# A change to a kernel

A Trainium2 kernel in raw Bass. Each change is traced through the code before it is run; then its result is given, and at the end why.

## The inputs

The reference program's inputs, by name, type and shape:

~~~text
L0_attn_x: float32 [4, 2048, 256]
L0_attn_w_qkv: float32 [768, 256]
L0_attn_w_out: float32 [256, 256]
L0_ffn_w_router: float32 [8, 256]
L0_ffn_w_gate: float32 [512, 256]
L0_ffn_w_down: float32 [8, 256, 512]
L0_c: float32 [4, 256]
L0_wmod: float32 [256, 1536]
~~~

## The kernel

This version passes the check below. Parts that the changes do not touch are left out, as marked.

~~~python
from contextlib import ExitStack
import concourse.bass as bass
from concourse import mybir
F32 = mybir.dt.float32
BF16 = mybir.dt.bfloat16
F32R = mybir.dt.float32r
I32 = mybir.dt.int32
ALU = mybir.AluOpType
ACT = mybir.ActivationFunctionType
AX_X = mybir.AxisListType.X
P = 128
D = 256
DC = D // P
# ... lines 14 to 20 left out
BATCH = 4
SEQ = 2048
TOK = BATCH * SEQ
TILES = TOK // P
GT = 4
# ... lines 26 to 31 stand in the diff
CAP = 1280
SLOTS = E * CAP
ROW = D + 4 + D
BW = 256
BS = CAP // BW
# ... lines 37 to 40 left out
def adaln_block(nc, x, wqkv, wo, wr, wg, wd, c, wmod, out, xe, mod_rows):
    with ExitStack() as ctx:
        def sb(name, shape, dt=F32):
            return ctx.enter_context(nc.sbuf_tensor(name, shape, dt))
# ... lines 45 to 48 left out
        X = sb("X", [P, TILES, D])
        QT = sb("QT", [P, 2, DC, GW])
        QM = sb("QM", [P, 2, 2, DC, P])
        KT = sb("KT", [P, 2, DC, GW])
        VA = sb("VA", [P, 2, GT, H, SW])
        hT = sb("hT", [P, 2, DC, GW], F32R)
        N1 = sb("N1", [P, GT, D])
        N2 = sb("N2", [P, GT, D])
        Hrow = sb("Hrow", [P, 2, GT, ROW])
        h2T = sb("h2T", [P, DC, GW])
        EX = sb("EX", [P, 2, GW])
# ... lines 60 to 66 left out
        w_qkv = sb("w_qkv", [P, 2, DC, 3 * D], F32R)
        w_o = sb("w_o", [P, DC, D])
        w_r = sb("w_r", [P, DC, 32])
        lgT = sb("lgT", [P, P])
        w_g = sb("w_g", [P, 2, DC, F], F32R)
        cT = sb("cT", [P, DC, BATCH])
# ... lines 73 to 79 stand in the diff
        before = sb("before", [P, P], BF16)
        ones = sb("ones", [P, P], BF16)
        headmask = sb("headmask", [P, DC * 2, SW])
        pairmask = sb("pairmask", [P, GT])
        parity = sb("parity", [P, 2])
# ... lines 85 to 105 left out
        lg = sb("lg", [P, GT, E])
# ... lines 107 to 117 left out
        pick = sb("pick", [P, 2, GT, E])
# ... lines 119 to 125 left out
        with ExitStack() as attention:
            Sm = attention.enter_context(nc.sbuf_tensor("Sm", [P, 2, H, P], F32))
# ... lines 128 to 131 left out
        Smf = Sm[:].rearrange("p a h i -> p (a h i)")
        def Smh(tp):
            return Sm[:, tp].rearrange("p h i -> p (h i)")[:, 0:H * CH].rearrange("p (r m i) -> p r m i", r=4, i=CH)
        tmp, sgn = (KT[0:BATCH, 1, i, :].rearrange("p (k d) -> p k d", k=2) for i in range(2))
        wmod_sb = Smf[:, 0:DC * 6 * D].rearrange("p (a n) -> p a n", a=DC)
        KTf = KT[:].rearrange("p a c n -> p (a c n)")
        QTf = QT[:].rearrange("p a c n -> p (a c n)")
        EXf = EX[:].rearrange("p a n -> p (a n)")
        Hf = Hrow[:].rearrange("p a t r -> p (a t r)")
        w_qkv_raw = Hf[:, 0:DC * 3 * D].rearrange("p (c n) -> p c n", c=DC)
        mod12 = Hf[0:BATCH, 2048:2048 + 4 * D].rearrange("p (k d) -> p k d", k=4)
        w_g_raw = h2T[:]
        hT_raw = N1[:].rearrange("p t d -> p (t d)").rearrange("p (c n) -> p c n", c=DC)
        VAf = VA[:].rearrange("p a t h w -> p (a t h w)")
        hid_raw = [VAf[:, i * 1024:(i + 1) * 1024].rearrange("p (f n) -> p f n", f=FC) for i in range(2)]
        qs_flat = QS[:].rearrange("p a f n -> p (a f n)")
        wq_flat = w_qkv[:].rearrange("p k c n -> p (k c n)")
        hid = [[a[:, k * 1024:(k + 1) * 1024].rearrange("p (f n) -> p f n", f=FC) for k in range(2)]
               for a in (qs_flat, hT[:].rearrange("p a c n -> p (a c n)"))]
        WD_raw = [N1[:], h2T[:].rearrange("p c n -> p (c n)").rearrange("p (f n) -> p f n", f=FC)]
        WD = [[wq_flat[:, k * 1024:(k + 1) * 1024].rearrange("p (f n) -> p f n", f=FC) for k in range(2)],
              [wq_flat[:, 2048:3072].rearrange("p (f n) -> p f n", f=FC), w_d_lo[:]]]
        Xr = [Hrow[:, i // 2, (i % 2) * 2:(i % 2) * 2 + 2, :] for i in range(4)]
        Xr.append(QTf[:, 0:2 * ROW].rearrange("p (a r) -> p a r", a=2))
# ... lines 156 to 161 left out
        PM = ctx.enter_context(nc.psum_tensor("PM", [P, 2, 512], F32))
        PJ, MD = [PJ0[:], PM[:, 0, :]], PM[:, 1, :]
# ... lines 164 to 168 left out
        lg_ps = PJ[1][:, P:2 * P].rearrange("p (t w) -> p t w", t=GT)
# ... lines 170 to 189 left out
        gb_in = [sem("gb_in0"), sem("gb_in1")]
        mb_in = sem("mb_in")
# ... lines 192 to 197 left out
        n1_ready = sem("n1_ready")
        pj_full = sem("pj_full")
        pj_read = sem("pj_read")
        phi_done = sem("phi_done")
        w_hi = sem("w_hi")
        w_lo = sem("w_lo")
        h_raw = sem("h_raw")
        h_hi = sem("h_hi")
        h_lo = sem("h_lo")
# ... lines 207 to 212 left out
        state_read = sem("state_read")
# ... lines 214 to 233 left out
        h2t_done = sem("h2t_done")
# ... lines 235 to 237 left out
        lgt_full = sem("lgt_full")
        lgt_done = sem("lgt_done")
        lg_full = sem("lg_full")
# ... lines 241 to 249 left out
        sent = [sem("sent0"), sem("sent1")]
# ... lines 251 to 265 left out
        stored = sem("stored")
        N_CONST = 14
        block = ctx.enter_context(nc.Block())
        def at_least(eng, s, n):
            if not (isinstance(n, int) and n <= 0):
                eng.wait_ge(s, n)
# ... lines 272 to 276 left out
        def tile_ok(n):
            return 0 <= n < TILES
        def routing(n):
            late = {TILES - 3: "pick", TILES - 2: "place", TILES - 1: "pick", TILES: "place"}
            if n in late:
                return GROUPS - 3 + (n - TILES + 3) // 2, late[n]
            return n // 4 - 2, ("columns", "first", "second", "place")[n % 4]
        def group_ok(n):
# ... lines 285 to 290 stand in the diff
        def _(sp):
            xg = x.rearrange("(g t p) d -> g p t d", t=GT, p=P)
            sp.dma_start(X[:, 0:GT, :], xg[0]).then_inc(x_in[0], 16)
            sp.wait_ge(x_in[0], 16)
            sp.dma_start(wmod_sb[:, :, 2 * D:6 * D], wmod[:, :, 2 * D:6 * D]).then_inc(wm_in[1], 16)
            sp.dma_start(X[:, GT:2 * GT, :], xg[1]).then_inc(x_in[1], 16)
            sp.wait_ge(wr_zero, 1)
            for dst, src in ((w_o[:], wo), (w_r[:, :, 0:E], wr), (w_g_raw, wg)):
                sp.dma_start(dst, src).then_inc(w_in, 16)
            sp.wait_ge(gate_fix, 5)
            sp.dma_start(mod_rows, mod12.rearrange("p k d -> p (k d)")).then_inc(mb_in, 16)
            for k in range(2):
                sp.wait_ge(x_in[k], 16)
# ... lines 304 to 331 stand in the diff
                    sp.wait_ge(wd_lo, ep * 2 + k - 1)
                sp.dma_start(WD_raw[k].rearrange("p f n -> p (f n)"),
                             wd[bass.ds((ep * 2 + k) * P, P), :]).then_inc(wd_in[k], 16)
            sp.wait_ge(h2t_done, 2 * GROUPS + 2)
            load_wd(0, 0, 0)
            for k in range(2):
                sp.wait_ge(sent[k], 128 * (GROUPS // 2))
            sp.wait_ge(av_done, TILES)
            sp.wait_ge(route, NR * GROUPS)
            def load_rows(ep, s, n):
                S = ep * (2 * BS) + s
                if n >= BS:
                    sp.wait_ge(ys_done, 2 * (S - BS) + 2)
                sp.dma_start(Xr[s % BS],
                             xe[bass.ds(S * BW, BW), :].rearrange("(a p) r -> p a r", p=P)
# ... lines 347 to 356 left out
        def _(pool):
            pool.memset(w_r[:], 0.0).then_inc(wr_zero, 1)
            pool.memset(erow[:], 0.0).then_inc(fills, 1)
            pool.memset(ident[:], 1.0).then_inc(fills, 1)
# ... lines 361 to 378 left out
            pool.affine_select(out=ident[:], in_=ident[:], pattern=[[-1, P]], compare_op=ALU.is_equal, fill=0.0,
# ... lines 380 to 391 left out
            def slot_(it, j, n):
                T = it * 8 + j
                G = it * 2 + j // 4
                gn, q, gp, tp = n // 4, j % 4, (j // 4) % 2, j % 2
# ... lines 396 to 402 stand in the diff
                        pool.wait_ge(rows_out, 2 * (g - GROUPS + 2) + 2)
                    pool.tensor_tensor(idle[:, 5:6], mhalf[:, 0:1], mhalf[:, 0:1], ALU.add).then_inc(rested, 1)
                    if g == 0:
                        pool.wait_ge(init_out, 16)
                if leaving and q == 0 and gn < GROUPS:
                    departure(gn - 3)
                def number(g):
                    pool.iota(Hrow[:, g % 2, :, D + 2:D + 3].rearrange("p t o -> p (t o)"), [[P, GT]], base=g * GW,
                              channel_multiplier=1, allow_small_or_imprecise_dtypes=True).then_inc(numbered, 1)
                def modulate():
                    hp = 1 - gp
                    if gn == 1 and q == 2:
                        pool.wait_ge(mb_in, 32)
                    b = (gn - 1) // 4
                    if gn >= 3 and q == 2:
                        pool.wait_ge(sent[hp], 128 * ((it - 1) if gp == 0 else it))
# ... lines 419 to 422 left out
                    for t in (2 * q - 4, 2 * q - 3):
                        pool.tensor_tensor(Hrow[:, hp, t, 0:D], N2[:, t, :],
# ... lines 425 to 434 left out
                def send_row(t, k, par=1 - gp):
                    pool.indirect_dma_start(
                        xe, bass.IndirectOffsetOnAxis(sloti[:, par, k, t:t + 1], 0), Hrow[:, par, t, :], None,
                        bounds_check=last_slot, oob_is_err=False).then_inc(sent[par], 16)
# ... lines 439 to 449 left out
                if n == TILES - 1:
# ... lines 451 to 456 left out
                    pool.wait_ge(sent[0], 128 * (GROUPS // 2 - 1))
# ... lines 458 to 464 left out
                if n == TILES:
# ... lines 466 to 472 left out
                    pool.wait_ge(sent[1], 128 * (GROUPS // 2 - 1))
# ... lines 474 to 478 left out
                if q == 0 and group_ok(gn + 1) and gn >= 0:
                    for cidx in range(DC):
                        pool.wait_ge(h_hi, 2 * (G + 1) + cidx + 1)
                        pool.tensor_tensor(hT[:, 1, cidx, :], hT_raw[:, cidx, :], hT[:, 0, cidx, :].bitcast(F32),
                                           ALU.subtract).then_inc(h_lo, 1)
# ... lines 484 to 506 left out
                if tile_ok(n - 1) and n % TPB == 1:
                    if n == 1:
                        pool.wait_ge(w_in, 48)
                        pool.wait_ge(mb_in, 32)
                    at_least(pool, op_full, T - 1)
                    pool.tensor_tensor(w_og[:], w_o[:], MB[:, n // TPB:n // TPB + 1, 0, :]
                                       .to_broadcast([P, DC, D]), ALU.mult).then_inc(w_og_done, 1)
# ... lines 514 to 541 left out
            pool.wait_ge(stored, 16 * GROUPS)
# ... lines 543 to 552 left out
        def _(act):
# ... lines 554 to 558 left out
            def early(j):
                if j == 3:
                    act.wait_ge(mod_mm, 1)
                    act.activation(saca[:, 0:DC, :], MA[:, 0:DC * BATCH].rearrange("p (a b) -> p a b", a=DC),
                                   ACT.Copy).then_inc(mod_ev, 1)
                    act.activation(saca[:, DC:2 * DC, :],
                                   MA[:, DC * BATCH:2 * DC * BATCH].rearrange("p (a b) -> p a b", a=DC),
                                   ACT.Copy, bias=1.0).then_inc(mod_ev, 1)
                    act.wait_ge(mod_ev, 2)
                if j == 9:
                    act.wait_ge(w_in, 48)
                    act.activation(w_g[:, 0], w_g_raw, ACT.Copy).then_inc(w_hi, 1)
                if j == 11:
                    act.wait_ge(consts, N_CONST)
                    act.dma_start(xe[:, 0:D + 4].rearrange("(p n) r -> p n r", p=P),
# ... lines 574 to 582 stand in the diff
                act.wait_ge(h_raw, 2 * N + cidx + 1)
                act.activation(hT[:, 0, cidx, :], hT_raw[:, cidx, :], ACT.Copy).then_inc(h_hi, 1)
            def stage1_qk(G, m, npar, n_next):
                N = G + 1
                act.wait_ge(pj_full, 8 * N + m + 3)
                if n_next >= 1 or m >= 2:
# ... lines 589 to 595 stand in the diff
                act.activation(dst, X[:, xt, :], ACT.Identity,
                               scale=rs[:, t:t + 1], bias=nb[:, t:t + 1]).then_inc(s_ready, 1)
            def ln2_norm(G, gn):
                act.wait_ge(rstd2, G)
                if gn >= 2:
                    act.wait_ge(h2_scaled, 4 * (G - 1))
                for t in range(GT):
                    normalise(N2[:, t, :], t, (G - 1) * GT + t, rs2, nb2, n2_ready)
            def last_norm(t):
                act.wait_ge(rstd2, GROUPS - 1 + (1 if t < GT - 1 else 2))
                act.wait_ge(h_lo, 2 * GROUPS)
                normalise(N1[:, t, :], t, (GROUPS - 1) * GT + t, rs2, nb2, n2_ready)
            def columns_scaled(cidx, cols, full):
                act.wait_ge(h2t_full, full)
                act.wait_ge(col2_done, 1)
                act.activation(h2T[:, cidx, cols], PJ[cidx][:, cols], ACT.Identity,
                               scale=saca2[:, DC + cidx:DC + cidx + 1],
                               bias=saca2[:, cidx:cidx + 1]).then_inc(h2t_done, 1)
            def rows_kept(g, half):
                late = g - GROUPS + 2
                act.wait_ge(sent[g % 2], 128 * (GROUPS // 2 - 1))
                act.wait_ge(back_full, 2 * late + half + 1)
                act.activation(Hrow[:, g % 2, 2 * half:2 * half + 2, 0:D],
                               PJ[half * late][:].rearrange("p (t d) -> p t d", t=2), ACT.Copy).then_inc(rows_out, 1)
            def weights(g):
# ... lines 621 to 623 left out
                if g >= 2:
                    act.wait_ge(sent[g % 2], 128 * (g // 2))
                act.activation(Hrow[:, g % 2, :, D + 3:D + 4], rk[:, 0, :].unsqueeze(2), ACT.Copy,
                               scale=-1.0, bias=float(E)).then_inc(gexp, 1)
            def last_group():
                columns_and_keys(TILES)
                for t in range(GT - 1):
                    last_norm(t)
                act.wait_ge(lgt_full, GROUPS - 1)
                act.wait_ge(back_full, 2)
                for cidx in range(DC):
                    columns_scaled(cidx, slice(0, 3 * P), 2 * (GROUPS - 1) + cidx + 1)
                last_norm(3)
                for cidx in range(DC):
                    columns_scaled(cidx, slice(3 * P, 4 * P), 2 * GROUPS + cidx + 1)
                for half in range(2):
                    rows_kept(GROUPS - 1, half)
                weights(GROUPS - 1)
            def ln1_norm(G, gl):
                L = G + 2
                act.wait_ge(rstd1, L + 1)
                if gl >= 1:
# ... lines 646 to 651 stand in the diff
            def next_tile_queries(n):
                q1, g1 = (n + 1) % 4, (n + 1) // 4
                act.wait_ge(phi_done, 4 * g1 + 4)
                if n >= 1:
                    act.wait_ge(sc_full, n)
                for odd in range(2):
                    act.activation(QM[:, (n + 1) % 2, odd], QT[:, g1 % 2, :, q1 * P:(q1 + 1) * P], ACT.Copy,
                                   scale=parity[:, odd:odd + 1]).then_inc(q_masked, 1)
            def columns_and_keys(n):
                c0, c1 = (0 if tile_ok(n - 1) else D), (2 * D if tile_ok(n + 1) else D)
                act.wait_ge(ak_full, n + 2)
                at_least(act, op_full, n - 1)
                at_least(act, state_full, n + 1 if tile_ok(n) else n)
                act.activation(AK[:, c0:c1], MD[:, c0:c1], ACT.Copy).then_inc(ak_done, 1)
            def stage1_v(G, u, npar, n_next):
                N = G + 1
                act.wait_ge(pj_full, 8 * N + u + 7)
                if n_next >= 2:
                    act.wait_ge(av_done, 4 * (N - 1))
                act.activation(VA[:, npar, 2 * u:2 * u + 2, :, 0:DH],
                               PJ[u][:].rearrange("p (t h e) -> p t h e", t=2, h=H),
                               ACT.Copy).then_inc(pj_read, 1)
            def slot_(it, j, n):
                T, G = n, n // 4
                gn, q, gp = n // 4, n % 4, (n // 4) % 2
                npar, nx = 1 - gp, n // 4 + 1
                if n >= TILES:
                    if n == TILES:
                        last_group()
                    return
# ... lines 682 to 691 stand in the diff
                        act.wait_ge(h2t_full, 2 * g + cidx + 1)
                        if g >= 1:
                            act.wait_ge(lg_full, g)
                        act.activation(h2T[:, cidx, :], PJ[cidx][:], ACT.Copy).then_inc(h2t_done, 1)
                if n == -1:
                    next_tile_queries(n)
                if stage1:
                    if q == 1:
                        stage1_qk(G, 0, npar, nx)
                    elif q == 2:
# ... lines 702 to 711 stand in the diff
                        columns_scaled(cidx, slice(0, GW), 2 * (GROUPS - 2) + cidx + 1)
                if n == TILES - 1:
                    rows_kept(GROUPS - 2, 0)
                if tile_ok(n) and tile_ok(n + 1) and q == 0:
                    next_tile_queries(n)
                if tile_ok(n):
                    act.wait_ge(av_done, T + 1)
# ... lines 719 to 724 stand in the diff
                        stage1_hi(G, cidx)
                if tile_ok(n) and tile_ok(n + 1) and q != 0:
                    next_tile_queries(n)
                if group_ok(gn - 1) and q == 1:
# ... lines 729 to 731 left out
                if q == 3 and group_ok(gn + 2):
                    ln1_norm(G, gn + 2)
                if stage1:
                    if q == 1:
                        stage1_qk(G, 1, npar, nx)
                    elif q == 2:
                        stage1_qk(G, 3, npar, nx)
                    elif q == 3:
                        stage1_v(G, 1, npar, nx)
                if routed and (step == "second" or step == "pick"):
# ... lines 742 to 744 left out
            def hidden(ep, s, n):
                S = ep * (2 * BS) + s
                for hh in range(2):
# ... lines 748 to 755 left out
                    act.activation(hid[s % 2][0][:, f, :], hid_raw[s % 2][:, f, :], ACT.Copy).then_inc(hid_hi, 1)
            def slots_hi(ep, s, n):
# ... lines 758 to 761 left out
                act.activation(XT[s % 2][:, 0].rearrange("p c n -> p (c n)"), PJ[s % 2][:],
                               ACT.Copy).then_inc(xt_hi, 1)
            def down_hi(ep, k, n):
# ... lines 765 to 767 left out
                act.activation(WD[k][0], WD_raw[k], ACT.Copy).then_inc(wd_hi, 1)
# ... lines 769 to 788 left out
        def _(dve):
            dve.memset(VA[:], 1.0).then_inc(dve_setup, 1)
            def early(j):
                if j == 0:
# ... lines 793 to 797 left out
                    for cc in range(DC):
                        dve.tensor_copy(headmask[:, 2 * cc:2 * cc + 2, :],
                                        parity[:].unsqueeze(2).to_broadcast([P, 2, SW])).then_inc(dve_setup, 1)
                    dve.scalar_tensor_tensor(tri64[:], tri[:, 0:CH], tri[:, CH - 1:CH], tri[:, CH:P], ALU.subtract,
                                             ALU.add).then_inc(dve_setup, 1)
                if j == 2:
                    dve.wait_ge(wq_in, 16)
                    dve.wait_ge(rstd1, 1)
                    dve.tensor_copy(w_qkv[:, 0], w_qkv_raw).then_inc(w_hi, 1)
                    dve.wait_ge(w_hi, 1)
                    dve.tensor_tensor(w_qkv[:, 1], w_qkv_raw, w_qkv[:, 0].bitcast(F32), ALU.subtract).then_inc(w_lo, 1)
                if j == 4:
                    for cidx in range(DC):
                        dve.wait_ge(h_hi, cidx + 1)
                        dve.tensor_tensor(hT[:, 1, cidx, :], hT_raw[:, cidx, :], hT[:, 0, cidx, :].bitcast(F32),
                                          ALU.subtract).then_inc(h_lo, 1)
# ... lines 814 to 838 left out
            def normalise_heads(T, first, second):
                on = MD.rearrange("p (h w) -> p h w", h=H)
                dve.wait_ge(on_full, T + 1)
                dve.tensor_scalar(den[:].unsqueeze(2), on[:, :, DH:DH + 1], DEN_EPS, None, ALU.max).then_inc(den_done, 1)
# ... lines 843 to 848 left out
                dve.tensor_tensor(An[:], on[:, :, 0:DH], rden[:].unsqueeze(2).to_broadcast([P, H, DH]),
# ... lines 850 to 852 left out
            def state(n, first, second):
# ... lines 854 to 857 left out
                at_least(dve, sbd_half, t)
                at_least(dve, sbd_done, t)
                dve.tensor_tensor(Snew[:], PM[:, :, 0:DC * 2 * SW].rearrange("p k (h w) -> p k h w", h=DC * 2),
                                  headmask[:].unsqueeze(1).to_broadcast([P, 2, DC * 2, SW]), ALU.mult
                                  ).then_inc(state_read, 1)
                first()
                dve.wait_ge(state_read, t + 1)
                dve.tensor_tensor(state_at(2 * t + 1), state_at(2 * t), Snew[:, 0], ALU.add).then_inc(sbd_half, 1)
                second()
                dve.wait_ge(sbd_half, t + 1)
                if (t + 1) % TPB == 0:
                    dve.memset(state_at(2 * t + 2), 0.0).then_inc(sbd_done, 1)
                else:
# ... lines 871 to 877 stand in the diff
                for t in range(GT):
                    dve.bn_aggr(mv[:, t, :], st[:, t, :]).then_inc(s_ag, 1)
                dve.wait_ge(s_ag, 4 * count)
                dve.tensor_scalar(nm[:].unsqueeze(2), mv[:, :, 0:1], -1.0, None, ALU.mult)
                dve.tensor_scalar(vp[:].unsqueeze(2), mv[:, :, 1:2], LN_EPS, None, ALU.add).then_inc(s_vp, 1)
            def ln1_stats(G, gp):
                L = G + 2
                dve.wait_ge(x_in[gp], 16 * (L // 2 + 1))
                for t in range(GT):
                    dve.bn_stats(st1[:, t, :], X[:, L * GT + t, :]).then_inc(bn1, 1)
            revb = rev[:].unsqueeze(1).to_broadcast([P, GT, E])
            def wide(a):
                return a.unsqueeze(2).to_broadcast([P, GT, E])
            def done(ins):
                ins.then_inc(route, 1)
            def choose(g, k):
                of = lg[:]
                if k > 0:
                    dve.wait_ge(route, NR * g + k)
                elif g == GROUPS - 1:
                    dve.wait_ge(lgt_full, GROUPS)
# ... lines 899 to 928 left out
            def place(g, k):
# ... lines 930 to 953 left out
                elif k == 4:
                    if g >= 2:
                        dve.wait_ge(sent[pg], 128 * (g // 2))
# ... lines 957 to 973 left out
            def row_stats(T):
                dve.wait_ge(x1_done, T + 1)
                dve.bn_stats(st2[:, T % GT, :], X[:, T, :]).then_inc(bn2, 1)
            def last_deviations(t0, t1, part, between):
# ... lines 978 to 985 left out
                dve.tensor_scalar(vp2[:, ts].unsqueeze(2), mv2[:, ts, 1:2], LN_EPS, None, ALU.add).then_inc(vpe2, 1)
# ... lines 987 to 996 left out
            def slot_(it, j, n):
                T, G = n, n // 4
                gn, q, gp = n // 4, n % 4, (n // 4) % 2
                npar = 1 - gp
                stage1 = group_ok(gn + 1)
                small = [0]
                g, step = routing(n)
                routed = group_ok(g)
# ... lines 1005 to 1072 left out
            def slot_meta(ep, s, n):
                S, par = ep * (2 * BS) + s, s % 2
                t = bs[par]
                first, other, wa, wb, w = (t[:, 2 * i:2 * i + 2].unsqueeze(2) for i in range(5))
# ... lines 1077 to 1079 left out
                dve.tensor_scalar(first, row[:, :, D + 3:D + 4], eno, None, ALU.is_equal).then_inc(meta, 1)
                if n >= 2:
                    dve.wait_ge(y_sent[par], 32 * (ep * BS + s // 2))
                dve.tensor_copy(desti[par][:].unsqueeze(2), row[:, :, D + 2:D + 3]).then_inc(meta, 1)
                dve.wait_ge(meta, 5 * S + 1)
                dve.tensor_scalar(other, first, -1.0, 1.0, ALU.mult, ALU.add).then_inc(meta, 1)
# ... lines 1086 to 1116 left out
        def _(pe):
            mm = pe.matmul
# ... lines 1119 to 1144 left out
            def scores(T):
# ... lines 1146 to 1149 left out
                at_least(pe, ot_done, T)
                for cc in range(DC):
                    for k in range(2):
                        for r in range(4):
                            rows = slice(32 * r, 32 * r + 32)
                            last = mm(SCW[part(k), r, cc * P:(cc + 1) * P],
                                      KT[rows, gp, cc, q * P + CH * k:q * P + CH * k + CH],
                                      QM[rows, T % 2, :, cc, part(k)], start=True, stop=True, skip_group_check=True)
                last.then_inc(sc_full, 1)
            def columns_and_keys(n):
                at_least(pe, state_read, n + 1 if tile_ok(n) else n)
                if tile_ok(n - 1):
                    pe.wait_ge(an_done, n)
                    a = An[:].rearrange("p h e -> p (h e)")
                    for cc in range(DC):
# ... lines 1165 to 1171 stand in the diff
                                            KT[:, (t // 4) % 2, cc, (t % 4) * P:(t % 4 + 1) * P], ident[:])
                last.then_inc(ak_full, 1)
            def from_state(T):
                q, gp = T % 4, (T // 4) % 2
                pe.wait_ge(sbd_done, T + 1)
                pe.wait_ge(sm_done, T + 1)
                for k in range(2):
                    for cc in range(DC):
                        for r in range(4):
                            rows, half = slice(32 * r, 32 * r + 32), slice(64 * (r % 2), 64 * (r % 2) + 64)
                            mm(OB[half, k, r // 2, cc, :],
                               Sbd[rows, (2 * T + k) % 4, cc, :, :].rearrange("p s w -> p (s w)"),
                               QT[rows, gp, cc, q * P + CH * k:q * P + CH * k + CH], start=(cc == 0), stop=False,
                               skip_group_check=True)
            def from_tile(T):
                q, gp = T % 4, (T // 4) % 2
                if q % 2 == 0:
                    pe.wait_ge(pj_read, 6 * (T // 4) + 5 + q // 2)
# ... lines 1190 to 1198 left out
            def add_to_state(n, g, routed, step):
                t = n + 1
                q, gp = t % 4, (t // 4) % 2
                pe.wait_ge(ak_done, n + 2)
                if q % 2 == 0:
                    pe.wait_ge(pj_read, 6 * (t // 4) + 5 + q // 2)
                N = n // 4 + 1
                if n >= 0:
                    if n % 4 == 0:
                        pe.wait_ge(pj_read, 6 * (n // 4) + 6)
                    elif group_ok(N):
                        if n % 4 == 1:
                            pe.wait_ge(h_raw, 2 * N + 2)
                        else:
                            pe.wait_ge(pj_read, 6 * N + 2 * (n % 4) - 2)
                    if routed and step == "columns":
                        pe.wait_ge(h2t_done, 2 * g + 2)
                    if routed and step in ("first", "pick"):
                        pe.wait_ge(taken, g + 1)
                    if n == TILES - 2:
                        pe.wait_ge(h2t_done, 2 * (GROUPS - 2) + 2)
                else:
                    pe.wait_ge(pj_read, 4)
                for cc in range(DC):
                    for k in range(2):
                        for r in range(4):
                            h = head(cc, r, 0)
                            last = mm(PM[32 * r:32 * r + 32, k, cc * 2 * SW:(cc + 1) * 2 * SW],
                                      Kn[part(k), cc * P + 32 * r:cc * P + 32 * r + 32],
                                      VA[part(k), gp, q, h:h + 2, :].rearrange("p s w -> p (s w)"),
                                      start=True, stop=True, skip_group_check=True)
                last.then_inc(state_full, 1)
            def head_rows(T):
                pe.wait_ge(ot_done, T + 1)
                pe.wait_ge(state_read, min(T + 2, TILES))
                for i in range(4):
                    cc, b = i // 2, i % 2
                    last = pe.transpose(MD[:, i * P:(i + 1) * P], OTs[:, b, cc].rearrange("p k i -> p (k i)"), ident[:])
                last.then_inc(on_full, 1)
            def out_product(T):
                if T % TPB == 0:
                    pe.wait_ge(w_og_done, T // TPB + 1)
                pe.wait_ge(ak_done, T + 3)
                at_least(pe, x1_done, T)
                g, step = routing(T + 1)
                if group_ok(g) and step == "place" and g < GROUPS - 2:
                    pe.wait_ge(route, NR * g + 15)
# ... lines 1246 to 1263 stand in the diff
                    pe.wait_ge(w_lo, 1)
                if m == 0:
                    pe.wait_ge(h_raw, 2 * N + 2)
                    pe.wait_ge(h_hi, 2 * N + 2)
                elif m >= 2:
                    pe.wait_ge(pj_read, 6 * N + m - 1)
                for i, (hp, wp) in enumerate(SPLIT):
# ... lines 1271 to 1277 stand in the diff
                N = G + 1
                pe.wait_ge(pj_read, 6 * N + 3 + u)
                for t in range(2):
                    for cc in range(DC):
                        for i, (hp, wp) in enumerate(SPLIT):
                            last = mm(PJ[u][:, t * D:(t + 1) * D],
                                      hT[:, hp, cc, (2 * u + t) * P:(2 * u + t + 1) * P],
                                      w_qkv[:, wp, cc, 2 * D:3 * D], start=(cc + i == 0),
                                      stop=(cc == DC - 1 and i == len(SPLIT) - 1))
                last.then_inc(pj_full, 1)
            def h2_transposes(g, gn):
# ... lines 1289 to 1294 left out
                if group_ok(gn) and g < GROUPS - 2:
                    pe.wait_ge(pj_read, 6 * gn + 6)
                else:
                    pe.wait_ge(h2t_done, 2 * g)
                if g == GROUPS - 2:
                    pe.wait_ge(col2_done, 1)
                for cc in range(DC):
                    for t in range(GT):
                        row = N2 if g == GROUPS - 2 else Hrow[:, g % 2]
                        last = pe.transpose(PJ[cc][:, t * P:(t + 1) * P], row[:, t, cc * P:(cc + 1) * P], ident[:])
                    last.then_inc(h2t_full, 1)
            def second_columns():
                pe.wait_ge(mb_in, 32)
                pe.wait_ge(h2t_done, 2 * (GROUPS - 2))
                pe.wait_ge(pj_read, 6 * GROUPS)
                for m in range(2 * DC):
# ... lines 1311 to 1324 stand in the diff
                pe.wait_ge(lgt_done, g + 1)
                pe.transpose(PJ[1][:, P:2 * P], lgT[:], ident[:]).then_inc(lg_full, 1)
            def rows_back(g, half):
                late = g - GROUPS + 2
                pe.wait_ge(h2t_done, 2 * g + 2 + 2 * late)
                if late == 0:
                    at_least(pe, rows_out, half)
                for t in (2 * half, 2 * half + 1):
                    for cc in range(DC):
                        last = pe.transpose(PJ[half * late][:, (t % 2) * D + cc * P:(t % 2) * D + (cc + 1) * P],
                                            h2T[:, cc, t * P:(t + 1) * P], ident[:])
                last.then_inc(back_full, 1)
            def last_columns(t0, t1):
# ... lines 1338 to 1340 left out
                for cc in range(DC):
                    for t in range(t0, t1):
                        last = pe.transpose(PJ[cc][:, t * P:(t + 1) * P], N1[:, t, cc * P:(cc + 1) * P], ident[:])
                    last.then_inc(h2t_full, 1)
            def last_logits(t0, t1):
                pe.wait_ge(ot_done, TILES)
                pe.wait_ge(h2t_done, 2 * GROUPS + (0 if t0 == 0 else 2))
                for t in range(t0, t1):
                    for cc in range(DC):
                        last = mm(last_lg[:, t, :], h2T[:, cc, t * P:(t + 1) * P], w_r[:, cc, :],
                                  start=(cc == 0), stop=(cc == DC - 1), skip_group_check=True)
                if t1 == GT:
                    last.then_inc(lgt_full, 1)
# ... lines 1354 to 1368 left out
            def positions(g, gn):
# ... lines 1370 to 1372 left out
                elif g == GROUPS - 2:
                    pe.wait_ge(taken, g + 1)
                all_ = pos_of(g)
                mm(all_, before[:], mask, start=True, stop=True, skip_group_check=True)
                for t in range(GT - 1):
                    mm(all_[:, t + 1:GT, :], ones[:], mask[:, t:t + 1, :].to_broadcast([P, GT - 1 - t, E]),
                       start=False, stop=True, skip_group_check=True)
                mm(all_, ones[:], macc[g % 2].unsqueeze(1).to_broadcast([P, GT, E]), start=False, stop=True,
                   skip_group_check=True).then_inc(pos_full, 1)
            def slot_(it, j, n):
                G, gn, q = n // 4, n // 4, n % 4
                stage1 = group_ok(gn + 1)
                g, step = routing(n)
                routed = group_ok(g)
                if n >= TILES:
                    if n == TILES:
                        last_group()
# ... lines 1390 to 1396 stand in the diff
                if routed and step == "columns":
                    h2_transposes(g, gn)
                if stage1:
                    if q == 1:
                        stage1_qk(G, 0)
                    elif q == 2:
# ... lines 1403 to 1412 stand in the diff
                    h2_transposes(GROUPS - 2, gn)
                if n == TILES - 1:
# ... lines 1415 to 1432 stand in the diff
                    pe.wait_ge(state_read, n + 2)
                if stage1:
                    if q == 1:
                        if group_ok(gn - 2):
                            pe.wait_ge(taken, G - 2 + 1)
                        stage1_qk(G, 1)
                    elif q == 2:
# ... lines 1440 to 1449 stand in the diff
            run_slots(slot_, early)
            pe.wait_ge(route, NR * GROUPS)
            pe.wait_ge(w_lo, 2)
            pe.wait_ge(sbd_done, TILES)
            pe.wait_ge(rested, GROUPS)
            spin(SB, 100)
            def slot_columns(ep, s, n):
# ... lines 1457 to 1460 left out
                for cc in range(DC):
                    for a in range(2):
                        last = pe.transpose(PJ[par][:, cc * BW + a * P:cc * BW + (a + 1) * P],
                                            Xr[s % BS][:, a, cc * P:(cc + 1) * P], ident[:])
# ... lines 1465 to 1507 left out
def kernel(L0_attn_x, L0_attn_w_qkv, L0_attn_w_out, L0_ffn_w_router, L0_ffn_w_gate, L0_ffn_w_down, L0_c, L0_wmod):
# ... lines 1509 to 1529 left out
    mod_rows = nc.dram_tensor("mod_rows", (BATCH, 4 * D), F32, kind="Internal").ap()
# ... lines 1531 to 1533 left out
~~~

## The check

Each version is built for the chip and then run in the instruction-level simulator with its race detector on. The run must end, and the outputs must be finite and agree with the reference within bounds. A version can fail by a data race, a semaphore race, a deadlock, NaN or inf, wrong values, a read of memory that it has not written, or a refusal by the build. The simulator fills memory that was never written with NaN and refuses most reads of bytes that still belong to an earlier tile. The race detector takes semaphore waits and drains, with what follows from them, as order. Queue order serves between TensorE's matmuls and transposes, except in the row-tile case below; on another engine it does not order a compute instruction's write after an earlier compute instruction's read, whatever the distance. It also counts as data races, when nothing orders them, two engines on one PSUM bank and 32-partition quadrant, reads included; two matmuls from different row tiles of one tiling mode into one bank and quadrant; and two Pool instructions in which different Q7 cores both read or both write the same 16 partitions, the cores being counted from each operand's start partition. A wait on an engine's compute instruction covers its earlier compute instructions. Most reads of SBUF or PSUM bytes last written under another tensor's name are refused, padding included.

## Change 1, to the kernel above

~~~diff
--- before.py
+++ after.py
@@ -26,6 +26,7 @@
 GROUPS = TILES // GT
 GW = GT * P
 TPB = SEQ // P
+GPB = TPB // GT
 E = 8
 F = 512
 FC = F // P
@@ -73,7 +74,7 @@
         cS = sb("cS", [P, DC, BATCH])
         saca = sb("saca", [P, 2 * DC, BATCH])
         saca2 = sb("saca2", [P, 2 * DC])
-        MB = sb("MB", [P, BATCH, 3, D]); MBx = sb("MBx", [P, 1024])
+        MB = sb("MB", [P, BATCH, 4, D])
         ident = sb("ident", [P, P])
         tri = sb("tri", [P, P])
         tri64 = sb("tri64", [P, CH])
@@ -285,6 +286,8 @@
             return 0 <= n < GROUPS
         def head(cc, r, s):
             return cc * HC + 2 * r + s
+        def lgt_of(g):
+            return PJ[1 if g == GROUPS - 2 else 0][:, 0:P]
         def part(k):
             return slice(CH * k, CH * k + CH)
         @block.sync
@@ -304,28 +307,26 @@
                 sp.dma_start(X[:, (2 + k) * GT:(3 + k) * GT, :], xg[2 + k]).then_inc(x_in[k], 16)
             sp.wait_ge(mb_in, 16)
             sp.dma_start(MB[:].rearrange("p b k d -> p b (k d)"),
-                         mod_rows[:, 0:3 * D].unsqueeze(0).to_broadcast([P, BATCH, 3 * D])).then_inc(mb_in, 16)
+                         mod_rows.unsqueeze(0).to_broadcast([P, BATCH, 4 * D])).then_inc(mb_in, 16)
             with sp.Fori(2, GROUPS // 2) as i:
                 for k in range(2):
                     sp.wait_ge(x_in[k], i * 16)
                     sp.dma_start(X[:, bass.ds(i * (2 * GT) + k * GT, GT), :],
                                  x[bass.ds((i * 2 + k) * GW, GW), :].rearrange("(t p) d -> p t d", p=P)
                                  ).then_inc(x_in[k], 16)
-            def leave(i, k):
-                g = i * 2 + k
+            def leave(g):
+                k = g % 2
                 sp.wait_ge(x1_done, g * GT + GT)
-                sp.dma_start(out[bass.ds(g * GW, GW), :].rearrange("(t p) d -> p t d", p=P),
-                             X[:, bass.ds(g * GT, GT), :]).then_inc(stored, 16)
-                at_least(sp, sent[k], i * 128)
-                sp.dma_start(Hrow[:, k, :, D + 4:ROW],
-                             mod_rows[bass.ds(i // 2, 1), 3 * D:4 * D].unsqueeze(1).to_broadcast([P, GT, D])
-                             ).then_inc(gb_in[k], 16)
+                sp.dma_start(out[g * GW:(g + 1) * GW, :].rearrange("(t p) d -> p t d", p=P),
+                             X[:, g * GT:(g + 1) * GT, :]).then_inc(stored, 16)
+                if g % GPB < 2:
+                    at_least(sp, sent[k], g // 2 * 128)
+                    sp.dma_start(Hrow[:, k, :, D + 4:ROW],
+                                 MB[:, g // GPB, 3, :].unsqueeze(1).to_broadcast([P, GT, D])).then_inc(gb_in[k], 16)
             sp.wait_ge(w_lo, 1)
-            for k in range(2):
-                leave(0, k)
-            with sp.Fori(1, GROUPS // 2) as i:
-                for k in range(2):
-                    leave(i, k)
+            sp.wait_ge(mb_in, 32)
+            for g in range(GROUPS):
+                leave(g)
             def load_wd(ep, k, n):
                 if n >= 1:
                     sp.wait_ge(wd_hi, ep * 2 + k - 1)
@@ -396,7 +397,7 @@
                 leaving = q < 2 and group_ok(gn - 3)
                 def departure(g):
                     at_least(pool, rested, g)
-                    pool.wait_ge(gb_in[g % 2], 16 * (g // 2 + 1))
+                    pool.wait_ge(gb_in[g % 2], 16 * (g // GPB + 1))
                     pool.wait_ge(route, NR * g + NR)
                     pool.wait_ge(numbered, g + 1)
                     if g >= GROUPS - 2:
@@ -574,9 +575,9 @@
                                   erow[:].to_broadcast([P, SLOTS // P, D + 4])).then_inc(init_out, 16)
             def stage1_transposed(G, cidx):
                 N = G + 1
-                act.wait_ge(pj_full, 8 * N + 2)
+                act.wait_ge(pj_full, 8 * N + cidx + 1)
                 b = N // 4
-                act.activation(hT_raw[:, cidx, :], PJ[cidx][:], ACT.Identity, scale=saca[:, DC + cidx, b:b + 1],
+                act.activation(hT_raw[:, cidx, :], PJ[1 - cidx][:], ACT.Identity, scale=saca[:, DC + cidx, b:b + 1],
                                bias=saca[:, cidx, b:b + 1]).then_inc(h_raw, 1)
             def stage1_hi(G, cidx):
                 N = G + 1
@@ -589,7 +590,7 @@
                     act.wait_ge(phi_done, 4 * N + m - 1)
                 if n_next >= 2:
                     act.wait_ge(av_done, 4 * (N - 1))
-                dst = QT if m < 2 else KT
+                dst = KT if m < 2 else QT
                 act.activation(EX[:, m % 2, :], PJ[m % 2][:], ACT.Exp)
                 act.activation(dst[:, npar, m % 2, :], PJ[m % 2][:], ACT.Relu).then_inc(pj_read, 1)
             def normalise(dst, t, xt, rs, nb, s_ready):
@@ -646,6 +647,9 @@
                     act.wait_ge(h_lo, 2 * L)
                 for t in range(GT):
                     normalise(N1[:, t, :], t, L * GT + t, rs1, nb1, n1_ready)
+            def logits_kept(g):
+                act.wait_ge(lgt_full, g + 1)
+                act.activation(lgT[:], lgt_of(g), ACT.Copy).then_inc(lgt_done, 1)
             def take(dst, src, s_full, g):
                 act.wait_ge(s_full, g + 1)
                 act.activation(dst[:], src, ACT.Copy).then_inc(taken, 1)
@@ -682,10 +686,11 @@
                 stage1 = group_ok(nx)
                 g, step = routing(n)
                 routed = group_ok(g)
+                if n == TILES - 1:
+                    logits_kept(g)
                 if routed and step in ("first", "pick"):
-                    act.wait_ge(lgt_full, g + 1)
-                    act.activation(lgT[:], PJ[1][:, 0:P], ACT.Copy).then_inc(lgt_done, 1)
-                if n >= -1 and q != 3:
+                    take(lg, lg_ps[:, :, 0:E], lg_full, g)
+                if n >= -1:
                     columns_and_keys(n)
                 if routed and step == "columns":
                     for cidx in range(DC):
@@ -702,10 +707,6 @@
                         stage1_qk(G, 2, npar, nx)
                     elif q == 3:
                         stage1_v(G, 0, npar, nx)
-                if n >= -1 and q == 3:
-                    columns_and_keys(n)
-                if routed and step in ("first", "pick"):
-                    take(lg, lg_ps[:, :, 0:E], lg_full, g)
                 if n == TILES - 2:
                     act.wait_ge(lg_full, GROUPS - 2)
                     for cidx in range(DC):
@@ -719,6 +720,8 @@
                     at_least(act, on_full, T)
                     act.activation(OTs[:].rearrange("p b c k i -> p k b c i"), OB, ACT.Copy
                                    ).then_inc(ot_done, 1)
+                if routed and step == "columns":
+                    logits_kept(g)
                 if stage1 and q == 0:
                     for cidx in range(DC):
                         stage1_transposed(G, cidx)
@@ -871,7 +874,7 @@
                     dve.tensor_tensor(state_at(2 * t + 2), state_at(2 * t + 1), Snew[:, 1], ALU.add).then_inc(sbd_done, 1)
             def phi(G, m, npar):
                 N = G + 1
-                dst = (QT if m < 2 else KT)[:, npar, m % 2, :]
+                dst = (KT if m < 2 else QT)[:, npar, m % 2, :]
                 dve.wait_ge(pj_read, 6 * N + m + 1)
                 dve.scalar_tensor_tensor(dst, dst, 1.0, EX[:, m % 2, :], ALU.add, ALU.min).then_inc(phi_done, 1)
             def ln_tail(st, mv, vp, nm, s_ag, s_vp, count):
@@ -1165,7 +1168,7 @@
                         last = pe.transpose(MD[:, cc * P:(cc + 1) * P], a[:, cc * P:(cc + 1) * P], ident[:])
                 if tile_ok(n + 1):
                     t = n + 1
-                    pe.wait_ge(phi_done, 4 * (t // 4) + 4)
+                    pe.wait_ge(phi_done, 4 * (t // 4) + 2)
                     at_least(pe, ak_done, n + 1)
                     for cc in range(DC):
                         last = pe.transpose(MD[:, D + cc * P:D + (cc + 1) * P],
@@ -1246,18 +1249,20 @@
                 for cc in range(DC):
                     last = mm(SB[:, 0:D], ATs[:, cc, :], w_og[:, cc, :], start=(cc == 0), stop=(cc == DC - 1))
                 last.then_inc(op_full, 1)
-            def stage1_transposes(G, gn):
+            def stage1_transposes(G, gn, cidx):
                 N = G + 1
-                pe.wait_ge(n1_ready, 4 * N + 4)
-                at_least(pe, pj_read, 6 * N)
-                if group_ok(gn - 2):
-                    pe.wait_ge(h2t_done, 2 * (G - 2) + 2)
-                if G >= 0:
-                    pe.wait_ge(state_read, 4 * G + 2)
-                for cc in range(DC):
-                    for t in range(GT):
-                        last = pe.transpose(PJ[cc][:, t * P:(t + 1) * P], N1[:, t, cc * P:(cc + 1) * P], ident[:])
-                    last.then_inc(pj_full, 1)
+                if cidx == 0:
+                    pe.wait_ge(n1_ready, 4 * N + 4)
+                    at_least(pe, pj_read, 6 * N)
+                    if group_ok(gn - 2):
+                        pe.wait_ge(h2t_done, 2 * (G - 2) + 2)
+                    if G >= 0:
+                        pe.wait_ge(state_read, 4 * G + 2)
+                elif group_ok(gn - 2):
+                    pe.wait_ge(lgt_done, G - 2 + 1)
+                for t in range(GT):
+                    last = pe.transpose(PJ[1 - cidx][:, t * P:(t + 1) * P], N1[:, t, cidx * P:(cidx + 1) * P], ident[:])
+                last.then_inc(pj_full, 1)
             def stage1_qk(G, m):
                 N = G + 1
                 if isinstance(G, int) and N == 0 and m == 0:
@@ -1271,7 +1276,7 @@
                     if m == 0 and hp == 1:
                         pe.wait_ge(h_lo, 2 * N + 2)
                     for cc in range(DC):
-                        last = mm(PJ[m % 2][:], w_qkv[:, wp, cc, m * P:(m + 1) * P], hT[:, hp, cc, :],
+                        last = mm(PJ[m % 2][:], w_qkv[:, wp, cc, (m + 2) % 4 * P:((m + 2) % 4 + 1) * P], hT[:, hp, cc, :],
                                   start=(cc + i == 0), stop=(cc == DC - 1 and i == len(SPLIT) - 1))
                 last.then_inc(pj_full, 1)
             def stage1_v(G, u):
@@ -1311,14 +1316,13 @@
                     last = pe.transpose(PJ[0][:, m * P:(m + 1) * P],
                                         MB[:, BATCH - 1, 1 + m // DC, (m % DC) * P:(m % DC + 1) * P], ident[:])
                 last.then_inc(col2_full, 1)
-            def logits(g, gn, stage1):
-                pe.wait_ge(state_read, min(4 * gn + 2, TILES))
-                if stage1:
-                    pe.wait_ge(h_raw, 2 * (gn + 1) + 2)
+            def logits(g):
+                if g == GROUPS - 2:
+                    pe.wait_ge(state_read, TILES)
                 pe.wait_ge(h2t_done, 2 * g + 2)
                 for cc in range(DC):
                     for t in range(GT):
-                        last = mm(PJ[1][32 * t:32 * t + 32, 0:P], w_r[:, cc, :], h2T[:, cc, t * P:(t + 1) * P],
+                        last = mm(lgt_of(g)[32 * t:32 * t + 32, :], w_r[:, cc, :], h2T[:, cc, t * P:(t + 1) * P],
                                   start=(cc == 0), stop=(cc == DC - 1), skip_group_check=True)
                 last.then_inc(lgt_full, 1)
             def logit_rows(g):
@@ -1390,7 +1394,9 @@
                     return
                 if tile_ok(n) and n > 0:
                     scores(n)
-                if n >= -1 and q != 3:
+                if routed and step in ("first", "pick"):
+                    logit_rows(g)
+                if n >= -1:
                     columns_and_keys(n)
                 if n == TILES - 3:
                     second_columns()
@@ -1403,10 +1409,6 @@
                         stage1_qk(G, 2)
                     elif q == 3:
                         stage1_v(G, 0)
-                if n >= -1 and q == 3:
-                    columns_and_keys(n)
-                if routed and step in ("first", "pick"):
-                    logit_rows(g)
                 if routed and step == "place":
                     positions(g, gn)
                 if n == TILES - 2:
@@ -1415,18 +1417,20 @@
                     rows_back(GROUPS - 2, 0)
                 if tile_ok(n):
                     from_state(n)
-                if n >= -1 and tile_ok(n + 1) and q == 0:
+                if n >= -1 and tile_ok(n + 1):
                     add_to_state(n, g, routed, step)
                 if tile_ok(n):
                     from_tile(n)
-                if n >= -1 and tile_ok(n + 1) and q != 0:
-                    add_to_state(n, g, routed, step)
+                if routed and step == "columns":
+                    logits(g)
                 if n == -1:
                     scores(0)
                 if stage1 and q == 0:
-                    stage1_transposes(G, gn)
+                    stage1_transposes(G, gn, 0)
                 if tile_ok(n - 1):
                     out_product(n - 1)
+                if stage1 and q == 0:
+                    stage1_transposes(G, gn, 1)
                 if tile_ok(n):
                     head_rows(n)
                 if stage1 and q > 0 and n >= -1:
@@ -1440,10 +1444,8 @@
                         stage1_qk(G, 3)
                     elif q == 3:
                         stage1_v(G, 1)
-                if routed and step == "columns":
-                    logits(g, gn, stage1)
                 if n == TILES - 2:
-                    logits(GROUPS - 2, gn, False)
+                    logits(GROUPS - 2)
                 if n == TILES - 1:
                     positions(GROUPS - 2, GROUPS)
                     rows_back(GROUPS - 2, 1)
~~~

### Trace

1. The hunks in order.
 - A new constant `GPB = TPB // GT` is 16 // 4 = 4.
 - `MB` grows to [P, 4, 4, 256] and `MBx` goes.
 - `lgt_of(g)` puts transposed logits in PJ[0], or in PJ[1] for g = 14.
 - The SP code loads all of `mod_rows` into `MB`. `leave(g)` is unrolled and writes the gate columns of Hrow from `MB` only when g % 4 < 2.
 - `departure` waits on gb_in at 16 * (g // 4 + 1).
 - `stage1_transposed` reads PJ[1 - cidx] after pj_full 8N + cidx + 1.
 - The q/k order swaps in `stage1_qk` (both engines) and in `phi`.
 - ACT gets `logits_kept`, and `take` and `columns_and_keys` move up.
 - The key transposes wait for phi_done + 2 instead of + 4.
 - `stage1_transposes` splits by cidx.
 - `logits` moves after `from_tile`, and `logit_rows` moves before `columns_and_keys`.
 - `add_to_state` always precedes `from_tile`.

2. Space: the old MB and MBx hold 3072 + 1024 = 4096 floats, the new MB 4 * 4 * 256 = 4096. Nothing grows. No printed line uses `MBx`; the left-out lines cannot be read.

3. Does SP read MB before it lands? The broadcast load raises mb_in from 16 to 32, and `sp.wait_ge(mb_in, 32)` stands before the first `leave`. The source `MB[:, g // GPB, 3, :].unsqueeze(1).to_broadcast([P, GT, D])` repeats elements only on the source side. The Trainium skill's DMA page says that a source may repeat. Each [P, GT, D] destination element is named once.

4. Do the gate counts fit? For k = 0 the writes come at g = 0, 4, 8, 12, so gb_in[0] reads 16, 32, 48, 64. `departure` asks 16 for g = 0 and 2, 32 for g = 4 and 6, and 64 for g = 12 and 14. The overwrite at g = 4 waits `sent[0]` at 2 * 128, which is groups 0 and 2 sent; at g = 12 it is 6 * 128. The next gate DMA therefore starts after the departure that waited for the previous one, and two increments cannot mix. Until the last rows are sent, the other printed Hrow writers use 0:D, D + 2 or D + 3, so a batch's gate survives its second group. The raw weights under Hrow are guarded by `w_lo` at 1, and mod12 by `mb_in` at 16.

5. Swapped projections: m = 0 uses weight columns (0 + 2) % 4 = 2, the first key chunk, and dst is KT; m = 2 uses chunk 0 into QT. `phi` agrees. Overwriting KT for N waits `av_done` at 4(N - 1), which covers all tiles of group N - 2. Key transposes need phi m = 0 and 1, which is 4 * (t // 4) + 2. QT is read by `next_tile_queries` after phi_done 4 * g1 + 4, and PE's `from_state` follows `scores`, whose QM operand ACT makes after that wait. The wait lines of `scores` (1146 to 1149) are left out, but QM has to be waited for there. No fault is visible in this part.

6. Next the banks. `PJ, MD = [PJ0[:], PM[:, 0, :]], PM[:, 1, :]`, so PJ[1] also holds half of the state and `lg_ps`, which is PJ[1][:, P:2P]. A steady q = 0 slot is n = 8: gn = 2, g = 0 "columns", N = 3.
 PE does `scores(8)`, `columns_and_keys(8)`, `h2_transposes` into PJ[0] and PJ[1], `from_state`, `add_to_state`, `from_tile`, `logits(0)` into PJ[0], transposes cidx 0 into PJ[1], `out_product(7)`, transposes cidx 1 into PJ[0], `head_rows(8)`.
 `add_to_state(8)` waits h2t_done 2, so the h2 columns have been read. `logits(0)` waits the same count and PJ[0] is free.

7. Does cidx 0 hit the state of tile 9? `pe.wait_ge(state_read, 4 * G + 2)` is 10, which is tile 9 read. Does cidx 1 hit the logits? `pe.wait_ge(lgt_done, G - 2 + 1)` is 1, after `logits_kept(0)`. Both are held.

8. Can slot 8 deadlock? ACT copies OTs after av_done 9, then runs `logits_kept(0)`, then `stage1_transposed` twice. PE's `from_tile` needs ak_done and h2t_done, which ACT gives before OTs. The cycle does not form.

9. Slot 9 is q = 1, step "first", g = 0. PE now runs `scores(9)`, then `logit_rows(0)`, before `columns_and_keys(9)` and `stage1_qk(G, 0)`. Its body is `pe.wait_ge(lgt_done, g + 1)` and `pe.transpose(PJ[1][:, P:2 * P], lgT[:], ident[:])`. The previous content of PJ[1] is the cidx 0 transposes of group 3, columns 0 to 511. ACT reads them in `stage1_transposed(G, 0)` from `PJ[1 - cidx][:]`, which raises h_raw to 7. What makes PE wait for that read?
 - lgt_done 1 does not: ACT's `logits_kept(0)` precedes `stage1_transposed` in its stream.
 - `out_product(7)` waits ak_done 10 and x1_done 7, and ak_done 10 comes at the start of ACT's slot 8.
 - `head_rows(8)` waits ot_done 9 and state_read 10. OTs precede `stage1_transposed`, and the state read is DVE's, fed by earlier matmuls.
 - `scores(9)` waits ot_done 9. The QM it needs comes from `next_tile_queries(8)`, which for q = 0 runs before the av_done wait, again ahead of the read.
 - The waits that do name h_raw 2N + 2 = 8 are in `stage1_qk` at m = 0 and in `add_to_state` at n % 4 == 1. Both now follow `logit_rows`.

10. In the earlier version `logit_rows` followed `stage1_qk(G, 0)`, whose `pe.wait_ge(h_raw, 2 * N + 2)` ordered it. The move leaves that wait behind. The hidden lines of `scores` could hold another wait, but one on h_raw has no reason there, as none of its operands or outputs involve it. So PE may write PJ[1] columns 128 to 255 while ACT reads that bank, all quadrants. The Trainium skill's PSUM page counts a TensorE write beside a ScalarE read in one bank and quadrant as a collision. If the write lands first, columns of group 3 are also wrong, but the missing order is the detector's concern in any timing.

11. Remaining places. `logit_rows(13)` at n = 61 has no stage 1 before it, and state_read 62 from `head_rows(60)` frees PJ[1]. `second_columns` follows it, so lgt_done 14 frees PJ[0]. `logits(14)` waits state_read 64 and uses PJ[1], and ACT's `logits_kept(14)` at n = 63 reads it there. The `add_to_state` waits on `taken` in "first" and "pick" protect `lg_ps`. These hold.

12. Weighing: the gate reuse, the swap and the bank choice close. The one fault is `logit_rows` in PJ[1] against ACT's `stage1_transposed(G, 0)`, first met at n = 9 and again at q = 1 while stage 1 runs. No printed wait orders the pair, so a race report is expected ahead of any numeric check.

Verdict before the run: it fails with a data race (chance of passing: 12 in 100).

### Result

The version failed with a data race.

~~~text
RaceCondition: Single-core race (core 0)
WRITE(N1) without proper synchronization with prior op READ(N1) which is PE instruction #13, but this WRITE is only synchronized with PE instructions through #12.
Prior Instruction I-7705 :  PE Matmult out=[dt.float32@PJ0_set:[[512, 128], [1, 128]]] in=[dt.float32@ident_set:[[128, 128], [1, 128]], dt.float32@N1_set+128:[[1024, 128], [1, 128]]] start_tensor_calc=True stop_tensor_calc=True is_transpose=True tile_size=(128, 128) tile_position=(0, 0) 
Current Instruction I-1706 : ACT Activation wait:S[pj_full]>=1 out=[dt.float32@N1_set:[[1024, 128], [1, 512]]] in=[dt.float32@PM_set:[[1024, 128], [1, 512]], dt.float32@saca_set:[[16, 128], [1, 1]], dt.float32@saca_set+8:[[16, 128], [1, 1]], 0] func=ActivationFunctionType.Identity  update:S[h_raw]++1
~~~

## Trying a fix

The message pairs PE #13, a transpose of `N1+128` into PJ0 (cidx 1, t = 0), with ACT's write of `N1` columns 0 to 511, which waits only `pj_full>=1` and so covers PE through #12. `hT_raw` is `N1` flattened to (c n): chunk 0 is rows t = 0 and 1 with all 256 columns. The cidx 1 transposes still read columns 128 to 255 of those rows. The changed line `8 * N + cidx + 1` admits the write after cidx 0 alone; the old 8N + 2 covered both. Step 4 to 11 missed this aliasing. ACT must wait for both groups; the split on PE can stay. The separate fault of steps 9 and 10 is mended too: `logit_rows(g)` needs `h_raw` 2(g + 3) + 1 while group g + 3 exists.

~~~diff
--- before.py
+++ after.py
@@ -576,5 +576,5 @@
             def stage1_transposed(G, cidx):
                 N = G + 1
-                act.wait_ge(pj_full, 8 * N + cidx + 1)
+                act.wait_ge(pj_full, 8 * N + 2)
                 b = N // 4
                 act.activation(hT_raw[:, cidx, :], PJ[1 - cidx][:], ACT.Identity, scale=saca[:, DC + cidx, b:b + 1],
@@ -1327,4 +1327,6 @@
                 last.then_inc(lgt_full, 1)
             def logit_rows(g):
+                if group_ok(g + 3):
+                    pe.wait_ge(h_raw, 2 * (g + 3) + 1)
                 pe.wait_ge(lgt_done, g + 1)
                 pe.transpose(PJ[1][:, P:2 * P], lgT[:], ident[:]).then_inc(lg_full, 1)
~~~

With 8N + 2, all N1 reads precede either overwrite. Between the two transpose groups PE runs only `out_product`, whose printed waits need nothing that ACT gives after `stage1_transposed`, so no cycle shows. For g = 0 the new PE wait is 7, raised by ACT in slot 8 before its `take`; from g = 13 it is absent, as no stage 1 runs. Bank order in the left-out `scores`, `positions` and DVE slot code remains the main risk. Chance of passing: 74 in 100.

The patched version passed the check.

The run confirms the two patched waits together in the simulator; the patched version was not run on a chip. The `pj_full` wait cures the reported fault. The `h_raw` wait was not tested alone. Given up is ACT's chance to take PJ[1] after the first batch; the split on PE remains. "ACT must wait for both groups" holds only while `hT_raw` lies over `N1`; a separate buffer would be another place to mend.

## Why change 1 failed

The deciding rule is code plus checker: a write must be ordered, by a wait or a drain or what follows from them, after every earlier read of its bytes by another engine, under whatever view they were read. Before the change the single wait of `8 * N + 2` gave that. A chip could give wrong values: the Trainium skill's overview calls unsynchronised access between engines a real hazard, and from n = 4 `out_product` stands between the batches, so late transposes could read overwritten rows.

The trace in hindsight. Right outcome by a wrong cause: the reported pair is in N1, not PJ[1]. Step 1 listed "reads PJ[1 - cidx] after pj_full 8N + cidx + 1", yet no step asked where the output `hT_raw` lies.

Step 12 is false: "The one fault is `logit_rows` in PJ[1]"; the N1 overlap is another, met already at N = 0.

The PJ[1] race of steps 9 and 10 was not reached by the failing run, but its argument agrees with the printed waits. The patched version orders that pair too, with `h_raw` at 7 for g = 0.

Steps 2, 5 and 10 leaned on left-out lines. For steps 2 and 5 the pass shows no failure in the simulator; for step 10 it shows nothing, because the patched version adds the `h_raw` wait itself.

To carry over. When a batch of reads is split and a consumer's wait is lowered to the first part, check whether the consumer's output overlaps, under any name, bytes that the second part still reads.
